# A change to a kernel

A Trainium2 kernel in raw Bass. Each change is traced through the code before it is run; then its result is given, and at the end why.

## The inputs

The reference program's inputs, by name, type and shape:

~~~text
x: float32 [32, 32, 512]
ctx_768: float32 [32, 257, 384]
mask_BxS2_bf1: bool [32, 257]
L0_xattn_Wq: float32 [512, 512]
L0_xattn_Wk: float32 [384, 512]
L0_xattn_Wv: float32 [384, 512]
L0_xattn_Wo: float32 [512, 512]
L0_attn_Wq: float32 [512, 512]
L0_attn_Wk: float32 [512, 512]
L0_attn_Wv: float32 [512, 512]
L0_attn_Wo: float32 [512, 512]
L0_attn_bo: float32 [512]
L0_ffn_n1_w: float32 [512]
L0_ffn_qkv_w: float32 [1536, 512]
L0_ffn_o_w: float32 [512, 512]
L0_ffn_n2_w: float32 [512]
L0_ffn_gate_w: float32 [8, 512]
L0_ffn_up_w: float32 [2048, 512]
L0_ffn_down_w: float32 [512, 2048]
~~~

## The kernel

This version passes the check below. Parts that the changes do not touch are left out, as marked.

~~~python
from contextlib import ExitStack
import concourse.bass as bass
from concourse import mybir
F32 = mybir.dt.float32
F32R = mybir.dt.float32r
U8 = mybir.dt.uint8
ALU = mybir.AluOpType
ACT = mybir.ActivationFunctionType
AX = mybir.AxisListType
P = 128
D = 512
KC = D // P
CC = 3
HD = 32
SEQ = 32
NB = 32
KEYS = 257
MAIN = KEYS - 1
PAIRS = NB // 2
TILES = NB * SEQ // P
HALVES = 2
HT = TILES // HALVES
HALF = HT * P
HPAIRS = PAIRS // HALVES
NE = 8
SCALE = float(HD) ** -0.5
BIG = 1.0e38
LN_EPS = 1e-5
RMS_EPS = 1e-6
DEN_EPS = 1e-8
TOPK_EPS = 1e-9
CREDIT = 1
UNITS = ["x_wo", "a_v", "a_k", "a_q", "a_wo", "f_v", "f_k", "f_q", "f_wo",
         "up0", "up1", "down0", "down1", "up2", "up3", "down2", "down3"]
NU = len(UNITS)
RING = 3
USE_WO = (0, 16, 32)
USE_V = (4, 20)
# ... lines 39 to 44 stand in the diff
        self.eng, self.sem, self.base, self.n = eng, sem, 0, 0
    def step(self, ins):
        ins.then_inc(self.sem, 1)
        self.n += 1
    def wait(self):
        self.eng.wait_ge(self.sem, self.base + self.n)
    def enter(self, i, per):
        self.before, self.per = self.base + self.n, per
        self.base, self.n = self.before + per * i, 0
    def leave(self, count):
        assert self.n == self.per, self.n
        self.base, self.n = self.before + self.per * count, 0
def wait(eng, sem, value):
    if not isinstance(value, int) or value > 0:
        eng.wait_ge(sem, value)
def stand_alone(eng, passed):
    eng.sem_inc(passed, 1)
def product(pe, out, left, right, first, last):
    pe.matmul(out, left[0], right[0], start=first, stop=False)
    pe.matmul(out, left[0], right[1], start=False, stop=False)
    return pe.matmul(out, left[1], right[0], start=False, stop=last)
class Shared:
    def __init__(self, nc, stack):
        self.raw = stack.enter_context(nc.sbuf_tensor("raw", [P, KC, D], F32))
        self.heads_raw = stack.enter_context(nc.sbuf_tensor("heads_raw", [P, KC, HALF], F32R))
        self.gate_raw = stack.enter_context(nc.sbuf_tensor("gate_raw", [P, KC, NE], F32))
        self.gate_s = [stack.enter_context(nc.sbuf_tensor(f"gate_{part}", [P, KC, P], F32R)) for part in ("hi", "lo")]
        self.rows = [stack.enter_context(nc.sbuf_tensor(name, [P, D], F32)) for name in ("n1_all", "n2_all", "bo_all")]
        self.diag = stack.enter_context(nc.sbuf_tensor("diag", [P, 16, P], F32))
        self.causal = stack.enter_context(nc.sbuf_tensor("causal", [P, SEQ], F32))
# ... lines 75 to 84 left out
def build(nc, x, ctx_main, ctx_last, mask, wq, wk, wv, units, gate, n1, n2, bo, out):
    heads_dram = nc.dram_tensor("heads_scratch", (PAIRS, P, 256), F32, kind="Internal").ap()
    vlast_dram = nc.dram_tensor("vlast_scratch", (NB, 4, P), F32, kind="Internal").ap()
    with ExitStack() as stack:
        banks = {}
        for name in ("proj0", "proj1", "tr0", "tr1", "s0", "s1", "o0", "o1"):
            banks[name] = stack.enter_context(nc.psum_tensor(name, [P, 512], F32))
# ... lines 92 to 96 left out
def cross_attention(nc, banks, ident, shared, x, ctx_main, ctx_last, mask, wq, wk, wv,
# ... lines 98 to 100 left out
    with ExitStack() as stack:
        def sb(name, shape, dt=F32):
            return stack.enter_context(nc.sbuf_tensor(name, shape, dt))
        def sem(name):
            return stack.enter_context(nc.semaphore(name))
# ... lines 106 to 110 left out
        out_bank = [banks["o0"], banks["o1"]]
# ... lines 112 to 172 left out
        def _(sp):
# ... lines 174 to 206 left out
            for row, vector in zip(shared.rows, (n1, n2, bo)):
# ... lines 208 to 231 left out
        def _(pool):
# ... lines 233 to 260 left out
            for part in last_s:
                pool.memset(part[:].bitcast(F32), 0.0).then_inc(last_zero, 1)
# ... lines 263 to 272 left out
            for part in gate_s:
                pool.memset(part[:].bitcast(F32), 0.0).then_inc(gate_step, 1)
            pool.memset(shared.causal[:], 0.0).then_inc(shared.causal_step, 1)
            pool.wait_ge(shared.causal_step, 1)
            for b in range(4):
                rows = slice(32 * b, 32 * b + 32)
                pool.affine_select(out=shared.causal[rows, :], in_=shared.causal[rows, :], compare_op=ALU.is_ge,
# ... lines 280 to 291 left out
        def _(act):
            def copy_k(t, par, j):
                q = 2 * t + par
                act.wait_ge(k_full[0], 2 * q + j + 1)
                act.activation(k_t[par][:, 2 * j, :, 0:MAIN],
                               proj[0][:].rearrange("p (b n) -> p b n", b=2), ACT.Copy).then_inc(k_done[0], 1)
            def copy_v(t, par, j):
                q = 2 * t + par
                act.wait_ge(v_full[0], 2 * q + j + 1)
                act.activation(v_sb[par][:, j, 0, :], proj[0][:], ACT.Copy).then_inc(v_done[0], 1)
# ... lines 302 to 309 left out
            def copy_pt(t, par, b):
                q = 2 * t + par
                act.wait_ge(pt_full[0], 2 * q + b + 1)
                act.activation(probs_t[:, b, 0].rearrange("p g n -> p (g n)"), tr[0][:], ACT.Copy
                               ).then_inc(pt_done[0], 1)
            def copy_xt(t):
                act.wait_ge(xt_full, t + 1)
                act.activation(x_t[0][:].rearrange("p c n -> p (c n)"), tr[0][:], ACT.Copy).then_inc(xt_hi, 1)
            def copy_q(t):
                act.wait_ge(qt_full, t + 1)
                for a in (0, 1):
                    rows = slice(32 * a, 32 * a + 32)
                    last = act.activation(q_diag[rows, :, rows],
                                          tr[0][rows, :].rearrange("p (n i) -> p n i", i=SEQ), ACT.Copy)
                last.then_inc(q_diag_ready, 1)
            for n, (raw, parts) in enumerate(((wk_raw, wk_s), (wv_raw, wv_s), (wq_raw, wq_s))):
                act.wait_ge(w_in[n], 16)
                act.activation(parts[0][:], raw[:], ACT.Copy).then_inc(w_hi, 1)
                if n == 0:
                    act.wait_ge(last_in, 16)
                    act.wait_ge(last_zero, 2)
                    act.activation(last_s[0][:, :, 0:NB], last_raw[:], ACT.Copy).then_inc(w_hi, 1)
                    act.wait_ge(ctx_in[0], 16)
                    act.activation(ctx_s[0][0][:], ctx_raw[0][:], ACT.Copy).then_inc(first_hi, 1)
# ... lines 334 to 336 left out
            act.activation(v_last.rearrange("p a (g d) -> p a g d", g=4), score_bank[0][0:NB, :].rearrange("p (g a d) -> p a g d", g=4, a=4), ACT.Copy
# ... lines 338 to 346 left out
            act.activation(gate_s[0][:, :, 0:NE], shared.gate_raw[:], ACT.Copy).then_inc(gate_step, 1)
# ... lines 348 to 374 left out
        def _(dve):
# ... lines 376 to 425 left out
            def copy_q(t):
                dve.wait_ge(qt_full, t + 1)
                for a in (2, 3):
                    rows = slice(32 * a, 32 * a + 32)
                    last = dve.tensor_copy(q_diag[rows, :, rows],
                                           tr[0][rows, :].rearrange("p (n i) -> p n i", i=SEQ))
                last.then_inc(q_diag_ready, 1)
            def finish_heads(t, par):
# ... lines 434 to 441 left out
                for b in range(2):
                    for a in range(4):
                        rows = slice(32 * a, 32 * a + 32)
                        part = dve.tensor_tensor(
                            heads[rows, 4 * b:4 * b + 4, :],
                            out_bank[b][rows, :].rearrange("p (g n) -> p g n", g=4)[:, :, rows],
                            last_part[rows, 4 * b:4 * b + 4, :], ALU.add)
                part.then_inc(pv_read, 1)
# ... lines 450 to 522 left out
        def _(pe):
            def keys(t, par, j, on=(0, 1)):
                q = 2 * t + par
                pe.wait_ge(ctx_ready, q + 1)
                if True:
                    for bank in on:
                        g = 2 * j + bank
                        if j == 0:
                            wait(pe, v_done[bank], 2 * q)
                        else:
                            pe.wait_ge(k_done[bank], 2 * q + 1)
                        for c in range(CC):
                            last = product(pe, proj[bank][:], [w[:, c, g * P:(g + 1) * P] for w in wk_s],
                                           [s[:, c, :] for s in ctx_s[par]], c == 0, c == CC - 1)
                        last.then_inc(k_full[bank], 1)
            def values(t, par, b, on=(0, 1)):
                q = 2 * t + par
                for bank in on:
                    if b == 0:
                        pe.wait_ge(k_done[bank], 2 * q + 2)
                    else:
                        pe.wait_ge(v_done[bank], 2 * q + 1)
                    at = slice(MAIN * b + P * bank, MAIN * b + P * bank + P)
                    for c in range(CC):
                        last = product(pe, proj[bank][:], [s[:, c, at] for s in ctx_s[par]],
                                       [w[:, c, :] for w in wv_s], c == 0, c == CC - 1)
                    last.then_inc(v_full[bank], 1)
            def scores(t, par):
                q = 2 * t + par
                for bank in range(2):
                    pe.wait_ge(k_done[bank], 2 * q + 2)
# ... lines 554 to 590 left out
            def attend(t, par):
                q = 2 * t + par
                for bank in range(2):
                    pe.wait_ge(v_done[bank], 2 * q + 2)
                pe.wait_ge(pv_read, q + CREDIT)
                for b in range(2):
                    for c in range(2):
                        pe.wait_ge(pt_done[c], 2 * q + b + 1 + CREDIT)
                    for g in range(KC):
                        for c in range(2):
                            last = pe.matmul(out_bank[b][:, g * P:(g + 1) * P], probs_t[:, b, c, g, :],
# ... lines 602 to 662 left out
def rest_of_layer(nc, banks, ident, shared, x, heads_dram, units, out):
    x_halves = x.rearrange("(h t p) d -> h p t d", h=HALVES, p=P)
    out_halves = out.rearrange("(h t p) d -> h p t d", h=HALVES, p=P)
    with ExitStack() as stack:
        def sb(name, shape, dt=F32):
            return stack.enter_context(nc.sbuf_tensor(name, shape, dt))
        def sem(name):
            return stack.enter_context(nc.semaphore(name))
# ... lines 671 to 675 left out
        out_bank = [banks["o0"], banks["o1"]]
        down_bank = score_bank + out_bank
# ... lines 678 to 680 left out
        res = sb("res", [P, HT, D])
        y = sb("y", [P, HT, D])
        heads_s = split_pair("heads_s", [P, KC, HALF])
        xt_s = sb("xt_s_hi", [P, KC, HALF], F32R), shared.heads_raw
        x_hat = [sb(f"c_x_hat{i}", [P, D]) for i in range(2)]
        q_t = [sb(f"q_t{i}", [P, HALF]) for i in range(2)]
        k_diag = [shared.diag, sb("k_diag1", [P, 16, P])]
        v_tok = sb("v_tok", [P, HT, D])
# ... lines 689 to 692 left out
        act_buf = [sb(f"act_buf{i}", [P, HALF]) for i in range(2)]
        h_s = split_pair("h_s", [P, 8, HALF])
        gate_s, causal = shared.gate_s, shared.causal
        logits = sb("logits", [NE, HALF])
        n1_all, n2_all, bo_all = shared.rows
        minus_half = sb("c_minus_half", [P, 1])
        stats = sb("c_stats", [P, HT, 6])
        mean_var = sb("c_mean_var", [P, HT, 2])
        square_sum = sb("square_sum", [P, HT])
        root_in = sb("root_in", [P, 2, HT])
        rstd = sb("c_rstd", [P, 2, HT])
# ... lines 704 to 706 left out
        top = sb("top", [P, HT, NE])
        g_small = sb("g_small", [P, 5, HT])
        weight = sb("weight", [P, HT])
# ... lines 710 to 713 left out
        unit_hi, unit_ready, down_half = sem("unit_hi"), sem("unit_ready"), sem("down_half")
        x_in = [sem(f"c_x_in{i}") for i in range(HT)]
        pool_step, dve_step = sem("c_pool_step"), sem("c_dve_step")
        p_full = [sem(f"p_full{i}") for i in range(2)]
        p_free = [sem(f"p_free{i}") for i in range(2)]
        t_full = [sem(f"t_full{i}") for i in range(2)]
        t_hi, x_hat_ready = sem("t_hi"), sem("c_x_hat_ready")
        t_free = [sem(f"t_free{i}") for i in range(2)]
        heads_hi, heads_whole = sem("heads_hi"), sem("heads_whole")
        heads_lo, heads_lo_pool = sem("heads_lo"), sem("heads_lo_pool")
        sc_full = [sem(f"sc_full{i}") for i in range(2)]
        at_full = [sem(f"at_full{i}") for i in range(2)]
        shifted, exp_ready, transposed = sem("shifted"), sem("exp_ready"), sem("transposed")
        pt_low, pt_high = sem("pt_low"), sem("pt_high")
        var_ready, rstd_ready = sem("c_var_ready"), sem("c_rstd_ready")
        y_ready, square_ready, rms_ready = sem("y_ready"), sem("square_ready"), sem("rms_ready")
        gate_full, logits_ready, gate_t_full = sem("gate_full"), sem("logits_ready"), sem("gate_t_full")
        top_ready, top_exp, weight_ready = sem("top_ready"), sem("top_exp"), sem("weight_ready")
        tanh_ready, silu_ready, h_hi, h_lo = sem("tanh_ready"), sem("silu_ready"), sem("h_hi"), sem("h_lo")
        down_full, down_read, final, stored = sem("down_full"), sem("down_read"), sem("final"), sem("stored")
        def proj_full(n, h):
            return p_full[n % 2], USES * h + n // 2 + 1 + CREDIT
        def proj_free(n, h):
            return p_free[n % 2], FREES * h + n // 2 + CREDIT
        def unit_used(u, h):
            if u < 0:
                return ((down_half, 2 * h + CREDIT), (down_full, 8 * h + CREDIT), (p_full[1], USES * h + CREDIT))[u + RING]
            last_use = {0: 3, 1: 7, 2: 14, 3: 15, 4: 19, 5: 23, 6: 30, 7: 31, 8: 35, 9: 39, 10: 43, 13: 47, 14: 51}
            if u in last_use:
                return proj_full(last_use[u], h)
# ... lines 744 to 756 stand in the diff
            def load_unit(h, u):
                for v in range(2):
                    wait(sp, unit_ready, 2 * (NU * h + u) + v - 1)
                    sp.dma_start(unit_raw[v], units[u, :, 2 * v:2 * v + 2, :]).then_inc(unit_in[v], 16)
            def half(h):
                for u in range(2, NU):
                    load_unit(h, u)
            def store(h, t):
                sp.wait_ge(final, 4 * h + t + 1)
                stand_alone(sp, passed_sp)
                sp.dma_start(out_halves[bass.ds(h, 1), :, t, :].rearrange("o p d -> (o p) d"), y[:, t, :]
                             ).then_inc(stored, 16)
            def load_x(h, t):
                sp.dma_start(res[:, t, :], x_halves[bass.ds(h, 1), :, t, :].rearrange("o p d -> (o p) d")
                             ).then_inc(x_in[t], 16)
            for t in range(HT):
                load_x(0, t)
            load_unit(0, 1)
            with sp.Fori(0, HALVES - 1) as h:
                half(h)
                load_unit(h + 1, 0)
                sp.wait_ge(p_full[1], USES * (h + 1) + CREDIT)
                for par in range(2):
                    sp.wait_ge(shared.heads_out[par], 16 * TILES + CREDIT)
                load_heads(sp, shared, heads_dram, h + 1)
                load_unit(h + 1, 1)
                for t in range(HT):
                    store(h, t)
                    load_x(h + 1, t)
            half(HALVES - 1)
            for t in range(HT):
                store(HALVES - 1, t)
            sp.wait_ge(stored, 16 * HT * HALVES + CREDIT)
        @block.gpsimd
        def _(pool):
            chain = Chain(pool, pool_step)
            def low_unit(h, u, vs=(0, 1)):
                hi, lo = unit_s[u % RING]
                for v in vs:
                    pool.wait_ge(unit_hi, 2 * (NU * h + u) + v + 1)
                    stand_alone(pool, passed_pool)
                    at = slice(2 * v, 2 * v + 2)
                    pool.tensor_tensor(lo[:, at, :], unit_raw[v], hi[:, at, :].bitcast(F32), ALU.subtract
                                       ).then_inc(unit_ready, 1)
            def low_heads(h, layer):
                pool.wait_ge(heads_whole, 2 * h + layer + 1)
                stand_alone(pool, passed_pool)
                pool.tensor_tensor(heads_s[1][:, 2, :], act_buf[1][:], heads_s[0][:, 2, :].bitcast(F32),
                                   ALU.subtract).then_inc(heads_lo_pool, 1)
            def root_var(h, stage, t):
                pool.wait_ge(var_ready, 8 * h + 4 * stage + t + 1)
# ... lines 808 to 812 left out
            def root_square(h, stage, t):
                pool.wait_ge(square_ready, 8 * h + 4 * (stage - 1) + t + 1 + CREDIT)
# ... lines 815 to 824 left out
            with pool.Fori(0, HALVES) as h:
# ... lines 826 to 837 left out
                low_heads(h, 0)
# ... lines 839 to 849 left out
                low_heads(h, 1)
                low_unit(h, 10)
                for t in range(HT):
# ... lines 853 to 857 left out
        def _(act):
            def high_unit(h, u, vs=(0, 1)):
                if vs[0] == 0:
                    act.wait_ge(*unit_used(u - RING, h))
                for v in vs:
                    act.wait_ge(unit_in[v], 16 * (NU * h + u + 1))
                    act.activation(unit_s[u % RING][0][:, 2 * v:2 * v + 2, :], unit_raw[v], ACT.Copy
                                   ).then_inc(unit_hi, 1)
            def high_xt(h, stage, t):
                n = 4 * stage + t
                act.wait_ge(t_full[n % 2], 6 * h + n // 2 + 1)
                act.activation(xt_s[0][:, :, t * P:(t + 1) * P],
                               tr[n % 2][:].rearrange("p (c n) -> p c n", c=KC), ACT.Copy).then_inc(t_hi, 1)
            def copy_v(h, layer, t):
                n = USE_V[layer] + t
                act.wait_ge(*proj_full(n, h))
                act.activation(v_tok[:, t, :], proj[n % 2][:], ACT.Copy).then_inc(p_free[n % 2], 1)
            def copy_k(h, layer, m):
                act.wait_ge(*proj_full(USE_KQ[layer] + 2 * m, h))
                for a in range(4):
                    rows = slice(32 * a, 32 * a + 32)
                    last = act.activation(k_diag[m % 2][rows, :, rows],
                                          proj[0][rows, :].rearrange("p (n j) -> p n j", j=SEQ), ACT.Copy)
                last.then_inc(p_free[0], 1)
            def copy_q(h, layer, m):
                act.wait_ge(*proj_full(USE_KQ[layer] + 2 * m + 1, h))
                act.activation(q_t[m % 2][:], proj[1][:], ACT.Copy).then_inc(p_free[1], 1)
            def copy_pt(h, layer, m):
                act.wait_ge(transposed, 8 * h + 4 * layer + m + 1)
                for b in (0, 1):
                    rows = slice(32 * b, 32 * b + 32)
                    last = act.activation(pt_diag[m % 2][rows, :, rows], pr_t[rows], ACT.Copy)
                last.then_inc(pt_low, 1)
# ... lines 891 to 900 stand in the diff
                else:
                    act.wait_ge(p_free[t % 2], FREES * h + (USE_WO[2] + t) // 2 + 1 + CREDIT)
                act.wait_ge(square_ready, 8 * h + 4 * (stage - 1) + t + CREDIT)
                act.activation(act_buf[0][:], y[:, t, :], ACT.Square, accum_out=square_sum[:, t:t + 1]
                               ).then_inc(square_ready, 1)
            def attention(h, layer):
                ahead = (5, 9)[layer]
                for m in range(KC):
                    copy_k(h, layer, m)
                    if m == 3:
                        high_unit(h, ahead, (0,))
                    if m >= 1:
                        exp(h, layer, m - 1)
                    copy_q(h, layer, m)
                    if m == 0:
                        high_unit(h, (4, 8)[layer])
                    if m == 3:
                        high_unit(h, ahead, (1,))
                    if m >= 2:
                        high_heads(h, layer, m - 2)
                    if m >= 1:
                        copy_pt(h, layer, m - 1)
                exp(h, layer, 3)
# ... lines 924 to 932 stand in the diff
                act.activation(heads_s[0][:].rearrange("p g (n i) -> p g n i", i=SEQ),
                               heads_raw.rearrange("p (n g i) -> p g n i", g=4, i=SEQ),
                               ACT.Copy).then_inc(heads_hi, 1)
                high_unit(h, 1)
                high_xt(h, 0, 0)
                high_xt(h, 0, 1)
                high_unit(h, 2)
                copy_v(h, 0, 0)
                high_xt(h, 0, 2)
                copy_v(h, 0, 1)
                high_xt(h, 0, 3)
                high_unit(h, 3, (0,))
                copy_v(h, 0, 2)
                high_unit(h, 3, (1,))
                copy_v(h, 0, 3)
                act.wait_ge(diag_ready, 3)
                attention(h, 0)
                square(h, 1, 0)
                square(h, 1, 1)
                square(h, 1, 2)
                high_xt(h, 1, 0)
                high_xt(h, 1, 1)
                copy_v(h, 1, 0)
                square(h, 1, 3)
                high_xt(h, 1, 2)
                high_unit(h, 7)
                copy_v(h, 1, 1)
                high_xt(h, 1, 3)
                copy_v(h, 1, 2)
                copy_v(h, 1, 3)
# ... lines 963 to 971 left out
                for f in range(2):
                    for j in range(9):
                        if j < 8:
                            n = USE_UP[f] + j
                            act.wait_ge(*proj_full(n, h))
                            if j >= 2:
                                act.wait_ge(h_lo, 16 * h + 8 * f + j - 1)
                            act.activation(act_buf[j % 2][:], proj[n % 2][:], ACT.Tanh, scale=0.5
                                           ).then_inc(tanh_ready, 1)
                        if f == 0 and j == 0:
                            act.wait_ge(gate_full, h + 1)
                            act.activation(logits[:], gate_bank[0:NE, :], ACT.Copy).then_inc(logits_ready, 1)
                        if j:
                            act.wait_ge(silu_ready, 16 * h + 8 * f + j + CREDIT)
                            act.activation(h_s[0][:, j - 1, :], act_buf[(j - 1) % 2][:], ACT.Copy, scale=0.5
                                           ).then_inc(h_hi, 1)
                        if f == 0 and j == 2:
                            act.wait_ge(top_ready, h + 1)
                            act.activation(top[:], top[:], ACT.Exp).then_inc(top_exp, 1)
                        if f == 0 and j == 1:
                            high_unit(h, 11)
                        if j == 4:
                            high_unit(h, (12, 16)[f])
                    if f == 0:
                        for u in (13, 14, 15):
                            high_unit(h, u)
        @block.vector
        def _(dve):
            chain = Chain(dve, dve_step)
            def low_xt(h, stage, t):
                n = 4 * stage + t
                at = slice(t * P, (t + 1) * P)
                dve.wait_ge(t_hi, 12 * h + n + 1)
# ... lines 1005 to 1020 stand in the diff
                row = y[:, t, :] if stage == 2 else res[:, t, :]
                dve.wait_ge(*proj_full(n, h))
                if stage == 0:
                    dve.wait_ge(x_in[t], 16 * h + 16)
                dve.tensor_tensor(row, proj[n % 2][:], row, ALU.add).then_inc(p_free[n % 2], 1)
                if stage < 2:
                    dve.wait_ge(p_free[n % 2], FREES * h + n // 2 + 1 + CREDIT)
                    chain.step(dve.bn_stats(stats[:, t, :], row))
                    chain.wait()
                    stand_alone(dve, passed_dve)
                    dve.bn_aggr(mean_var[:, t, :], stats[:, t, :]).then_inc(var_ready, 1)
            def x_hat_free(h, stage, t):
                if t >= 2:
                    dve.wait_ge(t_full[t % 2], 6 * h + (4 * stage + t) // 2)
            def layer_norm(h, stage, t):
                dve.wait_ge(rstd_ready, 8 * h + 4 * stage + t + 1)
                if stage == 0:
                    x_hat_free(h, 0, t)
                    dve.tensor_scalar(x_hat[t % 2][:], res[:, t, :], mean_var[:, t, 0:1], rstd[:, 0, t:t + 1],
                                      ALU.subtract, ALU.mult).then_inc(x_hat_ready, 1)
                else:
                    dve.tensor_scalar(y[:, t, :], res[:, t, :], mean_var[:, t, 0:1], rstd[:, 0, t:t + 1],
                                      ALU.subtract, ALU.mult).then_inc(y_ready, 1)
            def rms_norm(h, stage, t):
                dve.wait_ge(rms_ready, 8 * h + 4 * (stage - 1) + t + 1)
                x_hat_free(h, stage, t)
                dve.scalar_tensor_tensor(x_hat[t % 2][:], y[:, t, :], rstd[:, 1, t:t + 1],
                                         (n1_all if stage == 1 else n2_all)[:], ALU.mult, ALU.mult
                                         ).then_inc(x_hat_ready, 1)
            def softmax(h, layer, m):
                n = 4 * layer + m
                bank = score_bank[n % 2][:].rearrange("p (n j) -> p n j", j=SEQ)
                dve.wait_ge(sc_full[n % 2], 4 * h + n // 2 + 1)
                if layer == 1:
                    chain.step(dve.tensor_tensor(masked[:], bank, causal[:].unsqueeze(1).to_broadcast([P, 16, SEQ]), ALU.add))
                    chain.wait()
                    bank = masked[:]
                chain.step(dve.tensor_reduce(row_max[:], bank, AX.X, ALU.max))
                chain.wait()
                dve.tensor_tensor(pr[:], bank, row_max[:].unsqueeze(2).to_broadcast([P, 16, SEQ]), ALU.subtract
                                  ).then_inc(shifted, 1)
            def softmax_end(h, layer, m):
                n = 4 * layer + m
                dve.wait_ge(exp_ready, 8 * h + n + 1)
                chain.step(dve.tensor_reduce(den[:], pr[:], AX.X, ALU.add))
                chain.wait()
                if layer == 0:
                    chain.step(dve.tensor_scalar(den[:], den[:], DEN_EPS, None, ALU.add))
                    chain.wait()
                chain.step(dve.reciprocal(r_den[:], den[:]))
                chain.wait()
                chain.step(dve.tensor_tensor(pr[:], pr[:], r_den[:].unsqueeze(2).to_broadcast([P, 16, SEQ]), ALU.mult))
                chain.wait()
                dve.wait_ge(pt_low, 8 * h + n + CREDIT)
                dve.transpose(pr_t[:], pr[:]).then_inc(transposed, 1)
                dve.wait_ge(transposed, 8 * h + n + 1)
                for b in (2, 3):
                    rows = slice(32 * b, 32 * b + 32)
                    last = dve.tensor_copy(pt_diag[m % 2][rows, :, rows], pr_t[rows])
                last.then_inc(pt_high, 1)
            def attention(h, layer):
                if layer == 0:
                    for t in range(HT):
                        chain.step(dve.tensor_tensor(res[:, t, :], res[:, t, :], bo_all[:], ALU.add))
                for m in range(KC):
                    softmax(h, layer, m)
                    if m == 3:
                        low_heads(h, layer, 1)
# ... lines 1089 to 1095 stand in the diff
                for t in range(HT):
                    chain.step(dve.max(top[:, t, :], gate_t_bank[:, t * NE:(t + 1) * NE]))
                chain.wait()
                chain.step(dve.tensor_copy(g_small[:, 0, :], top[:, :, 0]))
                chain.wait()
                dve.tensor_tensor(top[:], top[:], g_small[:, 0, :].unsqueeze(2).to_broadcast([P, HT, NE]),
                                  ALU.subtract).then_inc(top_ready, 1)
            def gate_weight(h):
                dve.wait_ge(top_exp, h + 1)
                chain.step(dve.tensor_reduce(g_small[:, 1, :], top[:], AX.X, ALU.add))
                chain.step(dve.tensor_tensor(g_small[:, 2, :], top[:, :, 0], top[:, :, 1], ALU.add))
                chain.wait()
                chain.step(dve.reciprocal(g_small[:, 3, :], g_small[:, 1, :]))
                chain.wait()
                chain.step(dve.tensor_tensor(g_small[:, 2, :], g_small[:, 2, :], g_small[:, 3, :], ALU.mult))
                chain.wait()
                chain.step(dve.tensor_scalar(g_small[:, 4, :], g_small[:, 2, :], TOPK_EPS, None, ALU.add))
                chain.wait()
                chain.step(dve.reciprocal(g_small[:, 3, :], g_small[:, 4, :]))
                chain.wait()
                dve.tensor_tensor(weight[:], g_small[:, 2, :], g_small[:, 3, :], ALU.mult).then_inc(weight_ready, 1)
            def silu(h, f, j):
                k = 8 * f + j
                dve.wait_ge(tanh_ready, 16 * h + k + 1)
                n = USE_UP[f] + j
                dve.scalar_tensor_tensor(act_buf[j % 2][:], act_buf[j % 2][:], 1.0, proj[n % 2][:], ALU.add, ALU.mult
                                         ).then_inc(silu_ready, 1)
            def low_h(h, f, j):
                k = 8 * f + j
                dve.wait_ge(h_hi, 16 * h + k + 1)
# ... lines 1126 to 1135 left out
            with dve.Fori(0, HALVES) as h:
# ... lines 1137 to 1157 left out
                dve.wait_ge(stored, 16 * HT * h + CREDIT)
# ... lines 1159 to 1177 left out
                rms_norm(h, 2, 1)
                low_xt(h, 2, 0)
                rms_norm(h, 2, 2)
                add_res(h, 2, 3)
                low_xt(h, 2, 1)
                rms_norm(h, 2, 3)
                low_xt(h, 2, 2)
                low_xt(h, 2, 3)
                for f in range(2):
                    for j in range(9):
                        if j < 8:
                            silu(h, f, j)
                        if f == 0 and j == 0:
                            gate_top(h)
                        if j:
                            low_h(h, f, j - 1)
                        if f == 0 and j == 2:
                            gate_weight(h)
                            dve.wait_ge(weight_ready, h + 1)
                    for t in range(HT):
                        add_down(h, f, t)
                        if f == 1:
                            dve.wait_ge(down_read, 8 * h + 4 * f + t + 1 + CREDIT)
                            dve.tensor_tensor(y[:, t, :], y[:, t, :], res[:, t, :], ALU.add).then_inc(final, 1)
            chain.leave(HALVES)
        @block.tensor
        def _(pe):
            def project(h, stage, t, cs=range(KC)):
                n = USE_WO[stage] + t
                u = (0, 4, 8)[stage]
# ... lines 1208 to 1221 stand in the diff
                    last.then_inc(p_full[n % 2], 1)
            def transpose_x(h, stage, t):
                n = 4 * stage + t
                pe.wait_ge(x_hat_ready, 12 * h + n + 1)
                pe.wait_ge(t_free[n % 2], 6 * h + n // 2 + CREDIT)
                for c in range(KC):
                    last = pe.transpose(tr[n % 2][:, c * P:(c + 1) * P], x_hat[n % 2][:, c * P:(c + 1) * P], ident[:])
                last.then_inc(t_full[n % 2], 1)
            def values(h, layer, t):
                n = USE_V[layer] + t
                u = (1, 5)[layer]
                if t == 0:
                    pe.wait_ge(unit_ready, 2 * NU * h + 2 * u + 2)
                pe.wait_ge(t_free[t % 2], 6 * h + (4 * layer + t) // 2 + 1 + CREDIT)
                pe.wait_ge(*proj_free(n, h))
                for c in range(KC):
                    last = product(pe, proj[n % 2][:], [s[:, c, t * P:(t + 1) * P] for s in xt_s],
                                   [s[:, c, :] for s in unit_s[u % RING]], c == 0, c == KC - 1)
                last.then_inc(p_full[n % 2], 1)
            def features(h, u, n, m, half=None):
                if m == 0:
                    pe.wait_ge(unit_ready, 2 * NU * h + 2 * u + 2)
                k = n - USE_UP[0]
                if k < 2:
                    pe.wait_ge(*proj_free(n, h))
                else:
                    pe.wait_ge(silu_ready, 16 * h + k - 1 + CREDIT)
                at = slice(0, HALF) if half is None else slice(half * HALF // 2, (half + 1) * HALF // 2)
                for c in range(KC):
                    last = product(pe, proj[n % 2][:, at], [s[:, c, m * P:(m + 1) * P] for s in unit_s[u % RING]],
                                   [s[:, c, at] for s in xt_s], c == 0, c == KC - 1)
                if half != 0:
                    last.then_inc(p_full[n % 2], 1)
            def keys(h, layer, m):
                features(h, (2, 6)[layer], USE_KQ[layer] + 2 * m, m)
            def queries(h, layer, m):
                features(h, (3, 7)[layer], USE_KQ[layer] + 2 * m + 1, m)
            def scores(h, layer, m):
                n = 4 * layer + m
                k = (USE_KQ[layer] + 2 * m) // 2
                pe.wait_ge(p_free[0], FREES * h + k + 1 + CREDIT)
                pe.wait_ge(p_free[1], FREES * h + k + 1 + CREDIT)
                if n < 2:
                    pe.wait_ge(down_read, 8 * h + CREDIT)
                else:
                    pe.wait_ge(shifted, 8 * h + n - 1)
                for t in range(HT):
                    for b in range(4):
                        rows = slice(32 * b, 32 * b + 32)
                        last = pe.matmul(score_bank[n % 2][rows, t * P:(t + 1) * P],
                                         q_t[m % 2][:, t * P + 32 * b:t * P + 32 * b + 32],
# ... lines 1273 to 1292 stand in the diff
                    if m >= 1:
                        scores(h, layer, m - 1)
                    queries(h, layer, m)
                    if m >= 2:
                        attend(h, layer, m - 2)
                scores(h, layer, 3)
                project(h, layer + 1, 0, (0,))
                project(h, layer + 1, 1, (0,))
                attend(h, layer, 2)
                for c in (1, 2):
                    project(h, layer + 1, 0, (c,))
                    project(h, layer + 1, 1, (c,))
                attend(h, layer, 3)
                project(h, layer + 1, 0, (3,))
                project(h, layer + 1, 1, (3,))
            def gate_logits(h):
                pe.wait_ge(shifted, 8 * h + 8)
                for c in range(KC):
                    last = product(pe, gate_bank[:], [s[:, c, :] for s in gate_s], [s[:, c, :] for s in xt_s],
                                   c == 0, c == KC - 1)
                last.then_inc(gate_full, 1)
            def gate_transpose(h):
                pe.wait_ge(logits_ready, h + 1)
                stand_alone(pe, passed_pe)
                for t in range(HT):
                    last = pe.transpose(gate_t_bank[:, t * NE:(t + 1) * NE], logits[:, t * P:(t + 1) * P],
                                        ident[0:NE, 0:NE])
                last.then_inc(gate_t_full, 1)
            def down(h, f):
                for d in range(2):
                    u = (11, 15)[f] + d
                    pe.wait_ge(unit_ready, 2 * NU * h + 2 * u + 2)
                    pe.wait_ge(h_lo, 16 * h + 8 * f + 4 * d + 4)
                    for t in range(HT):
                        if d == 0 and f == 0:
# ... lines 1328 to 1334 stand in the diff
                            last = product(pe, down_bank[t][:], [s[:, 4 * d + c, t * P:(t + 1) * P] for s in h_s],
                                           [s[:, c, :] for s in unit_s[u % RING]],
                                           d == 0 and c == 0, d == 1 and c == KC - 1)
                        if d == 1:
                            last.then_inc(down_full, 1)
                        elif t == HT - 1:
                            last.then_inc(down_half, 1)
            for free in [down_half, down_full] + p_full + p_free + t_free + [silu_ready, pt_low, down_read, square_ready, stored]:
                pe.sem_inc(free, CREDIT)
            with pe.Fori(0, HALVES) as h:
                project(h, 0, 0)
                project(h, 0, 1)
                project(h, 0, 2)
                transpose_x(h, 0, 0)
                project(h, 0, 3)
                transpose_x(h, 0, 1)
                values(h, 0, 0)
                transpose_x(h, 0, 2)
                values(h, 0, 1)
                transpose_x(h, 0, 3)
                values(h, 0, 2)
                values(h, 0, 3)
                attention(h, 0)
                project(h, 1, 2)
                project(h, 1, 3)
                transpose_x(h, 1, 0)
                transpose_x(h, 1, 1)
                values(h, 1, 0)
                transpose_x(h, 1, 2)
                values(h, 1, 1)
# ... lines 1365 to 1377 left out
                for bank in range(2):
                    pe.wait_ge(t_free[bank], 6 * h + 6 + CREDIT)
# ... lines 1380 to 1425 left out
~~~

## The check

Each version is built for the chip and then run in the instruction-level simulator with its race detector on. The run must end, and the outputs must be finite and agree with the reference within bounds. A version can fail by a data race, a semaphore race, a deadlock, NaN or inf, wrong values, a read of memory that it has not written, or a refusal by the build. The simulator fills memory that was never written with NaN and refuses most reads of bytes that still belong to an earlier tile. The race detector takes semaphore waits and drains, with what follows from them, as order. Queue order serves between TensorE's matmuls and transposes, except in the row-tile case below; on another engine it does not order a compute instruction's write after an earlier compute instruction's read, whatever the distance. It also counts as data races, when nothing orders them, two engines on one PSUM bank and 32-partition quadrant, reads included; two matmuls from different row tiles of one tiling mode into one bank and quadrant; and two Pool instructions in which different Q7 cores both read or both write the same 16 partitions, the cores being counted from each operand's start partition. A wait on an engine's compute instruction covers its earlier compute instructions. Most reads of SBUF or PSUM bytes last written under another tensor's name are refused, padding included.

## Change 1, to the kernel above

~~~diff
--- before.py
+++ after.py
@@ -39,6 +39,7 @@
 USE_KQ = (8, 24)
 USE_UP = (36, 44)
 USES = 52 // 2
+AT_USES = (3, 2)
 FREES = 36 // 2
 class Chain:
     def __init__(self, eng, sem):
@@ -744,13 +745,14 @@
             if u in (11, 15):
                 return down_half, 2 * h + (1 if u == 11 else 2) + CREDIT
             return down_full, 8 * h + (4 if u == 12 else 8) + CREDIT
+        halves = (slice(0, HALF // 2), slice(HALF // 2, HALF))
         heads_raw = shared.heads_raw[:].bitcast(F32).rearrange("p t d -> p (t d)")
-        def low_part(h, layer, m):
+        def low_part(h, layer, m, part=1):
             if m == 2:
                 return heads_lo_pool, 2 * h + layer + 1
-            return heads_lo, 10 * h + HT + 3 * layer + (m + 1 if m < 2 else 3)
-        def bank_read(h, n):
-            return (heads_whole, 2 * h + n // 4 + 1) if n % 4 == 2 else low_part(h, n // 4, n % 4)
+            return heads_lo, 12 * h + HT + 4 * layer + (m + 1 if m < 2 else 3 + part)
+        def at_bank(m, part):
+            return 0 if part == 1 else m % 2
         block = stack.enter_context(nc.Block())
         @block.sync
         def _(sp):
@@ -891,10 +893,11 @@
             def exp(h, layer, m):
                 act.wait_ge(shifted, 8 * h + 4 * layer + m + 1)
                 act.activation(pr[:], pr[:], ACT.Exp, scale=SCALE).then_inc(exp_ready, 1)
-            def high_heads(h, layer, m):
-                n = 4 * layer + m
-                act.wait_ge(at_full[n % 2], 4 * h + n // 2 + 1)
-                act.activation(heads_s[0][:, m, :], out_bank[n % 2][:], ACT.Copy).then_inc(heads_hi, 1)
+            def high_heads(h, layer, m, part=None):
+                at = slice(0, HALF) if part is None else halves[part]
+                bank = at_bank(m, part)
+                act.wait_ge(at_full[bank], AT_USES[bank] * (2 * h + layer) + (3 if part == 1 else m // 2 + 1))
+                act.activation(heads_s[0][:, m, at], out_bank[bank][:, at], ACT.Copy).then_inc(heads_hi, 1)
             def square(h, stage, t):
                 if stage == 1:
                     act.wait_ge(y_ready, 4 * h + t + 1)
@@ -924,9 +927,9 @@
                 high_heads(h, layer, 2)
                 act.activation(act_buf[1][:], out_bank[0][:], ACT.Copy).then_inc(heads_whole, 1)
                 copy_pt(h, layer, 3)
-                high_unit(h, ahead + 1, (0,))
-                high_heads(h, layer, 3)
-                high_unit(h, ahead + 1, (1,))
+                high_heads(h, layer, 3, 0)
+                high_heads(h, layer, 3, 1)
+                high_unit(h, ahead + 1)
             with act.Fori(0, HALVES) as h:
                 high_unit(h, 0)
                 act.wait_ge(heads_in, 16 * h + 16)
@@ -1005,16 +1008,16 @@
                 dve.tensor_tensor(xt_s[1][:, :, at], tr[n % 2][:].rearrange("p (c n) -> p c n", c=KC),
                                   xt_s[0][:, :, at].bitcast(F32), ALU.subtract).then_inc(t_free[n % 2], 1)
             def low_raw_heads(h, t):
-                dve.wait_ge(heads_hi, 9 * h + 1)
+                dve.wait_ge(heads_hi, 11 * h + 1)
                 at = slice(t * P, (t + 1) * P)
                 dve.tensor_tensor(heads_s[1][:, :, at].rearrange("p g (n i) -> p g n i", i=SEQ),
                                   heads_raw.rearrange("p (n g i) -> p g n i", g=4, i=SEQ)[:, :, 4 * t:4 * t + 4],
                                   heads_s[0][:, :, at].rearrange("p g (n i) -> p g n i", i=SEQ).bitcast(F32),
                                   ALU.subtract).then_inc(heads_lo, 1)
-            def low_heads(h, layer, m):
-                n = 4 * layer + m
-                dve.wait_ge(heads_hi, 9 * h + 1 + n + 1)
-                dve.tensor_tensor(heads_s[1][:, m, :], out_bank[n % 2][:], heads_s[0][:, m, :].bitcast(F32),
+            def low_heads(h, layer, m, part=None):
+                count, at = (m + 1, slice(0, HALF)) if part is None else (4 + part, halves[part])
+                dve.wait_ge(heads_hi, 11 * h + 1 + 5 * layer + count)
+                dve.tensor_tensor(heads_s[1][:, m, at], out_bank[at_bank(m, part)][:, at], heads_s[0][:, m, at].bitcast(F32),
                                   ALU.subtract).then_inc(heads_lo, 1)
             def add_res(h, stage, t):
                 n = USE_WO[stage] + t
@@ -1089,7 +1092,8 @@
                     softmax_end(h, layer, m)
                     if m == 1:
                         low_heads(h, layer, 0)
-                low_heads(h, layer, 3)
+                low_heads(h, layer, 3, 0)
+                low_heads(h, layer, 3, 1)
             def gate_top(h):
                 dve.wait_ge(gate_t_full, h + 1)
                 stand_alone(dve, passed_dve)
@@ -1208,14 +1212,14 @@
                 if stage == 0:
                     if t == 0:
                         pe.wait_ge(silu_ready, 16 * h + CREDIT)
-                    pe.wait_ge(heads_lo, 10 * h + t + 1)
+                    pe.wait_ge(heads_lo, 12 * h + t + 1)
                 if cs[0] == 0:
                     pe.wait_ge(*proj_free(n, h))
                 for c in cs:
                     if t == 0 and c % 2 == 0:
                         pe.wait_ge(unit_ready, 2 * (NU * h + u) + c // 2 + 1)
-                    if t == 0 and stage:
-                        pe.wait_ge(*low_part(h, stage - 1, c))
+                    if stage and (t == 0 or t == 2 and c == 3):
+                        pe.wait_ge(*low_part(h, stage - 1, c, t // 2))
                     last = product(pe, proj[n % 2][:], [s[:, c, t * P:(t + 1) * P] for s in heads_s],
                                    [s[:, c, :] for s in unit_s[u % RING]], c == 0, c == KC - 1)
                 if c == KC - 1:
@@ -1273,20 +1277,25 @@
                                          k_diag[m % 2][:, 4 * t + b, :], start=True, stop=True)
                 last.then_inc(sc_full[n % 2], 1)
             def attend(h, layer, m):
-                n = 4 * layer + m
-                pe.wait_ge(pt_low, 8 * h + n + 1 + CREDIT)
-                pe.wait_ge(pt_high, 8 * h + n + 1)
-                if n < 2:
+                pe.wait_ge(pt_low, 8 * h + 4 * layer + m + 1 + CREDIT)
+                pe.wait_ge(pt_high, 8 * h + 4 * layer + m + 1)
+                if m >= 2:
+                    pe.wait_ge(*low_part(h, layer, m - 2))
+                elif layer == 1:
+                    pe.wait_ge(*low_part(h, 0, 3))
+                else:
                     pe.wait_ge(down_read, 8 * h + CREDIT)
-                else:
-                    pe.wait_ge(*bank_read(h, n - 2))
                 for t in range(HT):
+                    bank = at_bank(m, t // 2 if m == 3 else None)
+                    if m == 3 and t == 2:
+                        pe.wait_ge(heads_whole, 2 * h + layer + 1)
                     for a in range(4):
                         rows = slice(32 * a, 32 * a + 32)
-                        last = pe.matmul(out_bank[n % 2][rows, t * P:(t + 1) * P],
+                        last = pe.matmul(out_bank[bank][rows, t * P:(t + 1) * P],
                                          v_tok[:, t, m * P + 32 * a:m * P + 32 * a + 32],
                                          pt_diag[m % 2][:, 4 * t + a, :], start=True, stop=True)
-                last.then_inc(at_full[n % 2], 1)
+                    if t == HT - 1 or m == 3 and t == 1:
+                        last.then_inc(at_full[bank], 1)
             def attention(h, layer):
                 for m in range(KC):
                     keys(h, layer, m)
@@ -1328,7 +1337,7 @@
                             if t < 2:
                                 pe.wait_ge(top_ready, h + 1)
                             else:
-                                pe.wait_ge(*bank_read(h, 4 + t))
+                                pe.wait_ge(*low_part(h, 1, 3))
                         elif d == 0:
                             pe.wait_ge(down_read, 8 * h + t + 1 + CREDIT)
                         for c in range(KC):
~~~

### Trace

1. The diff, hunk by hunk.
 - A constant `AT_USES = (3, 2)` is added.
 - `halves` is added. `low_part` takes `part` and counts `heads_lo` 12 per half. `bank_read` goes and `at_bank` comes.
 - ACT `high_heads` reads half a bank on request, waiting on `at_full[bank]`.
 - ACT `high_unit(h, ahead + 1)` moves behind two `high_heads(…, 3, part)`.
 - DVE `low_raw_heads` and `low_heads` take a `heads_hi` stride of 11.
 - DVE attention ends with two half-width `low_heads`.
 - PE `project` waits for chunk 3 in two parts.
 - PE `attend` puts m=3, t=0,1 in `o1` and t=2,3 in `o0`, with new waits.
 - PE `down` waits on `low_part(h, 1, 3)`.

2. `at_full` arithmetic. `attend` increments at t=3 always, and for m=3 also at t=1. Per layer, `o0` gets increments from m=0, m=2 and m=3 t=3, so 3. `o1` gets them from m=1 and m=3 t=1, so 2. This equals `AT_USES`. ACT waits in h=0, layer 0: m=0 `o0` 1; m=1 `o1` 1; m=2 `o0` 2; m=3 part 0 `o1` 2; part 1 `o0` 3. For h=1, layer 1 the bases are 9 and 6, with last values 12 and 8, and two halves of two layers produce exactly 12 and 8. The counts agree.

3. `heads_hi` arithmetic. ACT increments once for the raw heads, then five times per layer: m=0,1,2 and two parts. That is 11 per half. DVE waits for `11 * h + 1 + 5 * layer + count`, with count 1 or 2 for m=0,1 and 4 or 5 for the parts. In h=1, layer 1, part 1 this is 11+1+5+5=22, the total after both halves. The heads_whole copy uses another semaphore.

4. `heads_lo` arithmetic. DVE gives 4 raw increments, then m=0, m=1, part 0 and part 1 in each layer, so 12. `low_part` gives 12h+4+4·layer+1, 2, 3, 4. For h=0 the values are 5,6,7,8 and 9,10,11,12, and h=1 starts its raw waits at `12 * h + t + 1` = 13. Only DVE increments it, in order, so no other increment can meet a wait.

5. Can a matmul of `attend` overwrite a bank that is still being read? m=2 into `o0` waits `low_part(…, 0)`, the DVE read of m=0. That read itself waited for ACT's copy through `heads_hi`. m=3 t=0,1 into `o1` waits `low_part(…, 1)`. For t=2,3 into `o0` the readers of m=2 are ACT's `high_heads(h, layer, 2)` and the copy into `act_buf[1]`; Pool reads only `act_buf[1]`. The second increments `heads_whole`, and `pe.wait_ge(heads_whole, 2 * h + layer + 1)` stands at t=2, covering ACT's earlier read as well.

6. Layer 1, m=0 and m=1 wait `low_part(h, 0, 3)` with the default part=1. That is the last DVE read, of `o0`, with DVE's part 0 read of `o1` before it, and ACT's copies before both. In layer 0 the `down_read` wait remains. `down` for t=2,3 writes `o0` and `o1` and waits `low_part(h, 1, 3)`, value 12h+12, which covers both banks.

7. Do PE and a reader share a bank during the split? While t=2,3 write `o0`, ACT and DVE may read `o1`, filled at t=0,1. The part 1 reader waits for `at_full[0]` at t=3. Different banks may be used at the same time, and the Trainium skill's PSUM page makes bank and quadrant the unit of collision, so the split is clean. All these matmuls contract over 128 partitions, so no pair of row tiles arises.

8. Data placement. `halves[0]` is columns 0:256 and `halves[1]` is 256:512. `attend` writes t=0,1 to columns 0:256 of `o1`, and t=2,3 to 256:512 of `o0`. `high_heads` and `low_heads` take the same columns of the bank from `at_bank(3, part)`: 1 for part 0, 0 for part 1. Every column read was written in this m=3. Operands stay fp32 in PSUM on ACT and DVE, legal for both.

9. `project`, stages 1 and 2. At t=0, c=3 it waits part 0 and reads columns 0:128; t=1 reads 128:256 behind the same wait on the PE queue. At t=2, c=3, `t // 2` is 1, so the wait is for part 1, columns 256:384; t=3 follows it. At c=2 the pool form ignores part. The DVE write of 256:512 beside PE's read of 0:256 touches disjoint bytes.

10. Were other buffers leaning on the removed order? `pt_diag[1]` is rewritten by `copy_pt(3)` after `high_heads(2)`, whose wait follows `attend(1)`. DVE's m=3 write follows `low_heads(h, layer, 1)`. For layer 1, both engines have passed part 1, hence all of `attend(0, 3)`. `heads_s` in layer 1 is rewritten after an `at_full` that lies behind PE's stage 1 products. These all close.

11. Deadlock around the moved `high_unit`. Units 6 and 10 are not needed by PE before `attend(3)`: the products there use units 4 and 8. ACT's part 0 needs `attend(3)` t=1; t=2 needs `heads_whole`, issued by ACT before `copy_pt(3)`. PE's chunk 2 product, before `attend(3)`, needs Pool's `low_heads`, which waits only for `heads_whole` and whatever precedes it on Pool. In layer 1 the printed order is `low_heads(h, 1)` then `low_unit(h, 10)`, safe. In layer 0, Pool lines 826 to 837 are left out; a `low_unit` of unit 6 before `low_heads(h, 0)` would close a cycle. Nothing printed shows that.

12. Slot reuse in that move: unit 6 takes slot 0 after unit 3, waiting `proj_full(15)`; unit 10 takes slot 1 after unit 7, waiting `proj_full(31)`. The order of `unit_hi` increments, 5 before 6, 9 before 10, is unchanged.

13. Forecast. No fault is found in counts, banks or columns. The riskiest new access is PE's t=2 write of `o0` in m=3, closed by `pe.wait_ge(heads_whole, 2 * h + layer + 1)`. What remains is the unprinted Pool order of layer 0. The version is expected to pass.

Verdict before the run: it passes the check (chance of passing: 90 in 100).

### Result

The version passed the check.

## Why change 1 passed

A near version failed with a data race:

~~~text
PsumBankConflict: PSUM bank conflict (core 0): Activation READ(o1) and the earlier PE WRITE(o1) both use PSUM bank 7, partitions 0-31, and nothing orders them: the earlier instruction is PE instruction #2325 and engine Activation is only synchronized with PE instructions through #2320.
Prior Instruction I-4007 :  PE Matmult out=[dt.float32@o1_set+384:[[512, 32], [1, 128]]] in=[dt.float32@pt_diag1_set+1536:[[2048, 128], [1, 128]], dt.float32@v_tok_set+1920:[[2048, 128], [1, 32]]] start_tensor_calc=True stop_tensor_calc=True tile_size=(128, 32) tile_position=(0, 0) 
[cut]
~~~

From that version to this one (the hunks that bear on the fault; one other is left out):

~~~diff
--- before.py
+++ after.py
@@ -40,5 +40,5 @@
 USE_UP = (36, 44)
 USES = 52 // 2
-AT_USES = (2, 3)
+AT_USES = (3, 2)
 FREES = 36 // 2
 class Chain:
@@ -752,6 +752,6 @@
                 return heads_lo_pool, 2 * h + layer + 1
             return heads_lo, 12 * h + HT + 4 * layer + (m + 1 if m < 2 else 3 + part)
-        def bank_read(h, n):
-            return (heads_whole, 2 * h + n // 4 + 1) if n % 4 == 2 else low_part(h, n // 4, n % 4)
+        def at_bank(m, part):
+            return 0 if part == 1 else m % 2
         block = stack.enter_context(nc.Block())
         @block.sync
@@ -895,7 +895,8 @@
                 act.activation(pr[:], pr[:], ACT.Exp, scale=SCALE).then_inc(exp_ready, 1)
             def high_heads(h, layer, m, part=None):
-                count, at = (m // 2 + 1, slice(0, HALF)) if part is None else (2 + part, halves[part])
-                act.wait_ge(at_full[m % 2], AT_USES[m % 2] * (2 * h + layer) + count)
-                act.activation(heads_s[0][:, m, at], out_bank[m % 2][:, at], ACT.Copy).then_inc(heads_hi, 1)
+                at = slice(0, HALF) if part is None else halves[part]
+                bank = at_bank(m, part)
+                act.wait_ge(at_full[bank], AT_USES[bank] * (2 * h + layer) + (3 if part == 1 else m // 2 + 1))
+                act.activation(heads_s[0][:, m, at], out_bank[bank][:, at], ACT.Copy).then_inc(heads_hi, 1)
             def square(h, stage, t):
                 if stage == 1:
@@ -1017,5 +1018,5 @@
                 count, at = (m + 1, slice(0, HALF)) if part is None else (4 + part, halves[part])
                 dve.wait_ge(heads_hi, 11 * h + 1 + 5 * layer + count)
-                dve.tensor_tensor(heads_s[1][:, m, at], out_bank[m % 2][:, at], heads_s[0][:, m, at].bitcast(F32),
+                dve.tensor_tensor(heads_s[1][:, m, at], out_bank[at_bank(m, part)][:, at], heads_s[0][:, m, at].bitcast(F32),
                                   ALU.subtract).then_inc(heads_lo, 1)
             def add_res(h, stage, t):
@@ -1277,19 +1278,23 @@
                 last.then_inc(sc_full[n % 2], 1)
             def attend(h, layer, m):
-                n = 4 * layer + m
-                pe.wait_ge(pt_low, 8 * h + n + 1 + CREDIT)
-                pe.wait_ge(pt_high, 8 * h + n + 1)
-                if n < 2:
+                pe.wait_ge(pt_low, 8 * h + 4 * layer + m + 1 + CREDIT)
+                pe.wait_ge(pt_high, 8 * h + 4 * layer + m + 1)
+                if m >= 2:
+                    pe.wait_ge(*low_part(h, layer, m - 2))
+                elif layer == 1:
+                    pe.wait_ge(*low_part(h, 0, 3))
+                else:
                     pe.wait_ge(down_read, 8 * h + CREDIT)
-                else:
-                    pe.wait_ge(*bank_read(h, n - 2))
                 for t in range(HT):
+                    bank = at_bank(m, t // 2 if m == 3 else None)
+                    if m == 3 and t == 2:
+                        pe.wait_ge(heads_whole, 2 * h + layer + 1)
                     for a in range(4):
                         rows = slice(32 * a, 32 * a + 32)
-                        last = pe.matmul(out_bank[n % 2][rows, t * P:(t + 1) * P],
+                        last = pe.matmul(out_bank[bank][rows, t * P:(t + 1) * P],
                                          v_tok[:, t, m * P + 32 * a:m * P + 32 * a + 32],
                                          pt_diag[m % 2][:, 4 * t + a, :], start=True, stop=True)
-                    if t == HT - 1 or m == 3 and t == HT // 2 - 1:
-                        last.then_inc(at_full[n % 2], 1)
+                    if t == HT - 1 or m == 3 and t == 1:
+                        last.then_inc(at_full[bank], 1)
             def attention(h, layer):
                 for m in range(KC):
~~~

The easiest place to break is chunk m=3, now handed over in halves. PE signals at t=1 and goes on writing t=2 and t=3 while ACT and DVE may read the first half.

In the near version all four blocks went to `out_bank[n % 2]`, for m=3 `o1`. After the early `at_full` increment, ACT's read of `o1` was ordered only through PE instruction #2320. The write #2325 to `o1_set+384`, the t=3 columns, was ordered by nothing. The message gives the rule: two engines on one bank and partitions 0-31 conflict. The columns differ, but the PSUM page also counts by bank × quadrant.

Here `bank = at_bank(m, t // 2 if m == 3 else None)` puts t=0,1 in `o1` and t=2,3 in `o0`. Both readers use `at_bank(m, part)`. `AT_USES = (3, 2)` matches the increments per layer: `o0` from m=0, m=2 and the end of m=3; `o1` from m=1 and the middle of m=3.

The move makes `o0` busy again soon after m=2, whose last ACT read of it is the copy into `act_buf[1]`. `pe.wait_ge(heads_whole, 2 * h + layer + 1)` at t=2 holds PE until that copy and ACT's earlier `high_heads` are done.

On a chip. No chip run of this version is shown, and a pass in the simulator leaves that open.

The trace in hindsight. The forecast was right. Step 7 decided it, with steps 2, 5 and 8 supplying the counts, the wait on `o0` and the columns. Step 5 is false in "Pool reads only `act_buf[1]`": Pool's `low_heads` also reads `heads_s[0][:, 2, :]`. It still touches no PSUM, so the conclusion stands. Step 11 rested on left-out Pool lines for layer 0; the pass settles that no `low_unit` of unit 6 closes a cycle there.

To carry over. When a PSUM result is handed over in parts and nothing orders the writer's remaining blocks against the reader, check that they go to another bank or quadrant than the one being read, and that the last reader there is waited for before the first of them; disjoint columns of one bank and quadrant are not enough.
